# A change to a kernel

A Trainium2 kernel in Tile for eight cores. Each change is traced through the code before it is run; then its result is given, and at the end why.

## The inputs

From the reference program:

~~~python
kernel_name = 'mk_adaln_d1_jaxref_r8_5e3a0b'
~~~

The reference program's inputs, by name, type and shape, before any split over the cores:

~~~text
L0_attn_x: bfloat16 [4, 1024, 128]
L0_attn_W_q: bfloat16 [128, 128]
L0_attn_W_k: bfloat16 [128, 128]
L0_attn_W_v: bfloat16 [128, 128]
L0_attn_W_o: bfloat16 [128, 128]
L0_ffn_sg: bfloat16 [352, 128]
L0_ffn_su: bfloat16 [352, 128]
L0_ffn_sd: bfloat16 [128, 352]
L0_ffn_rg: bfloat16 [7, 352, 128]
L0_ffn_ru: bfloat16 [7, 352, 128]
L0_ffn_rd: bfloat16 [7, 128, 352]
L0_ffn_wr: bfloat16 [7, 128]
L0_ffn_rb: bfloat16 [7]
L0_c: bfloat16 [4, 128]
L0_wmod: bfloat16 [128, 768]
~~~

## The kernel

This version passes the check below.

~~~python
import numpy as np
import ml_dtypes
import concourse.bass as bass
import concourse.tile as tile
from concourse import mybir
BF = mybir.dt.bfloat16
F32 = mybir.dt.float32
I32 = mybir.dt.int32
U32 = mybir.dt.uint32
ALU = mybir.AluOpType
ACT = mybir.ActivationFunctionType
AX = mybir.AxisListType
NT = 22
I_DIM = 352
EPS = 1e-5
def input_shard_spec():
    return {
        "L0_attn_x": (("core_a", "core_b"), None, None),
        "L0_c": (("core_a", "core_b"), None),
    }
def _tables():
    bf = ml_dtypes.bfloat16
    d = 8
    inv = 10000.0 ** (-2.0 * np.arange(4, dtype=np.float64) / d)
    pos = np.arange(1024, dtype=np.float64)
    ang = pos[None, :] * inv[:, None]
    cos = np.cos(ang)
    sin = np.sin(ang)
    ck = np.zeros((128, 1024))
    sk = np.zeros((128, 1024))
    for p in range(128):
        i = (p % 8) // 2
        ck[p] = cos[i]
        sk[p] = -sin[i] if p % 2 == 0 else sin[i]
    tok = np.arange(1792)
    tok = tok // 128 * 128 + tok % 64 * 2 + tok % 128 // 64
    cp_, sp_ = ck[:, tok[:1024]], sk[:, tok[:1024]]
    ktab = np.concatenate([cp_[:, :512], sp_[:, :512], cp_[:, 512:], sp_[:, 512:]], axis=1).astype(bf)
    sc = 1.0 / np.sqrt(8.0)
    qtab = np.zeros((2, 128, 128 + 512 * 2))
    k = np.arange(128)[:, None]
    i = np.arange(64)[None, :]
    j = tok[None, :]
    kk = tok[:128, None]
    mrow = np.zeros((2, 128, 1792))
    for par in range(2):
        mrow[par] = np.where(j <= 2 * k + par + 768, 0.0, -1e30)
        qtab[par, :, 0:64] = np.where(kk <= 2 * i + par, 0.0, -30000.0)
        qtab[par, :, 64:128] = np.where(kk <= 2 * i + par, 1.0, 0.0)
        for g in range(2):
            sl = slice(512 * g + par, 512 * g + 512, 2)
            qtab[par, :, 128 + 512 * g : 384 + 512 * g] = ck[:, sl] * sc
            qtab[par, :, 384 + 512 * g : 640 + 512 * g] = sk[:, sl] * sc
    qtab = qtab.astype(bf)
    cst = np.zeros((128, 128 + 128 + 16 + 8))
    cst[:, 0:128] = np.eye(128)
    for p in range(128):
        cst[p ^ 1, 128 + p] = 1.0
        cst[p, 256 + p // 8] = 1.0
    cst[:, 272:280] = np.arange(8)[None, :]
    return ktab, qtab, cst.astype(bf), mrow.astype(bf)
def kernel(tc, ins, outs):
    nc = tc.nc
    out = outs[0]
    V, S, G, T = nc.vector, nc.scalar, nc.gpsimd, nc.tensor
    ktab_np, qtab_np, cst_np, mrow_np = _tables()
    mrow_d = nc.inline_tensor(mrow_np, name="mrow")
    ktab_d = nc.inline_tensor(ktab_np, name="ktab")
    qtab_d = nc.inline_tensor(qtab_np, name="qtab")
    cst_d = nc.inline_tensor(cst_np, name="cst")
    x_in = ins["L0_attn_x"]
    with (
        tc.sbuf_pool(name="const", bufs=1) as cp,
        tc.sbuf_pool(name="work", bufs=2) as wp,
        tc.sbuf_pool(name="pp", bufs=8) as pp,
        tc.psum_pool(name="acc", bufs=1) as ap,
        tc.psum_pool(name="aux", bufs=1) as xp,
        tc.tile_pool(name="dram", bufs=2, space=bass.MemoryType.DRAM) as dp,
    ):
        NOSYNC = mybir.DependencyInfo(mybir.DependencyClass.NoSync, mybir.DependencyReason.DATA)
        def after(a, b):
            tc.add_manual_dep(a.ins, b.ins.name, NOSYNC, reason="order")
        def aux(shape, dt=F32, name="aux"):
            return xp.tile(shape, dt, tag="aux", name=name)
        zz = cp.tile([128, 288], BF, name="zz")
        V.memset(zz[:], 0.0)
        hp_cm = tc.psum_pool(name="hp", bufs=6)
        hp = hp_cm.__enter__()
        def head(shape, dt=F32, name="head"):
            return hp.tile(shape, dt, tag="hp", name=name)
        wmt = head([128, 512], name="warm")
        def warm(n):
            for _ in range(n):
                T.matmul(wmt[:, 0:256], zz[:, 0:128], zz[:, 0:256], start=True, stop=True)
        with tc.manual_schedule(engines={mybir.EngineType.PE}):
            parp = T.snap(T.partition_id() % 2)
            warm(11)
        xt = cp.tile([128, 2, 2, 2, 128], BF, name="xt")
        xv = x_in[0, :, :].rearrange("(f k p j) d -> f k p j d", f=2, k=2, j=2)
        cst = cp.tile([128, 280], BF, name="cst")
        cT = cp.tile([128, 1], BF, name="cT")
        wmod = cp.tile([128, 768], BF, name="wmod")
        wnat = cp.tile([128, 4, 128], BF, name="wnat")
        ktab = cp.tile([128, 2, 2, 512], BF, name="ktab")
        qtab = cp.tile([128, 1152], BF, name="qtab")
        xq = cp.tile([128, 4, 128], BF, name="xq")
        gT = cp.tile([128, 1, NT * 128], BF, name="gT")
        uT = cp.tile([128, 1, NT * 128], BF, name="uT")
        dnat = cp.tile([128, NT * 128], BF, name="dnat")
        dsc = cp.tile([128, NT * 128], BF, name="dsc")
        dT = cp.tile([128, NT, 128], BF, name="dT")
        usp = cp.tile([128, 12, 128], BF, name="usp")
        wr = cp.tile([16, 128], BF, name="wr")
        rb = cp.tile([128, 8], BF, name="rb")
        epst = cp.tile([128, 1], F32, name="epst")
        V.memset(epst[:], EPS)
        V.memset(wr[:], 0.0)
        V.memset(rb[:], -1e30)
        sp = nc.sync
        S.preload_act_table_set("natural_log_exp_and_others")
        wn = ["L0_attn_W_q", "L0_attn_W_k", "L0_attn_W_v", "L0_attn_W_o"]
        ktv = ktab_d[:, :].rearrange("p (f c t) -> p f c t", f=2, c=2)
        sp.dma_start(out=xt[:, 0], in_=xv[0].rearrange("k p j d -> p k j d"))
        sp.dma_start(out=cT[:], in_=ins["L0_c"][:, :].rearrange("o d -> d o"))
        sp.dma_start(out=cst[:], in_=cst_d[:, :])
        sp.dma_start(out=wnat[:, 1, :], in_=ins[wn[1]][:, :])
        sp.dma_start(out=wmod[:, 0:256], in_=ins["L0_wmod"][:, 0:256])
        sp.dma_start(out=wnat[:, 0, :], in_=ins[wn[0]][:, :])
        sp.dma_start(out=ktab[:, 0, :, :], in_=ktv[:, 0, :, :])
        sp.dma_start(out=wnat[:, 2, :], in_=ins[wn[2]][:, :])
        apar = S.snap(S.partition_id() % 2)
        S.dma_start(out=qtab[:, 0:640], in_=qtab_d[bass.ds(apar, 1), :, 0:640].squeeze(0))
        pid = sp.partition_id()
        par = sp.snap(pid % 2)
        sp.dma_start(out=wmod[:, 256:768], in_=ins["L0_wmod"][:, 256:768])
        sp.dma_start(out=xt[:, 1], in_=xv[1].rearrange("k p j d -> p k j d"))
        sp.dma_start(out=ktab[:, 1, :, :], in_=ktv[:, 1, :, :])
        sp.dma_start(out=qtab[:, 640:1152], in_=qtab_d[bass.ds(par, 1), :, 640:1152].squeeze(0))
        sp.dma_start(out=wnat[:, 3, :], in_=ins[wn[3]][:, :])
        xqv = x_in[0, :, :].rearrange("(b p two) d -> two p b d", two=2, p=128)
        sp.dma_start(out=xq[:], in_=xqv[bass.ds(par, 1), :, :, :].squeeze(0))
        sp.dma_start(out=wr[0:7, :], in_=ins["L0_ffn_wr"][:, :])
        sp.dma_start(out=rb[:, 0:7], in_=ins["L0_ffn_rb"][:].unsqueeze(0).to_broadcast([128, 7]))
        sp.dma_start(out=dnat[:, 0:352], in_=ins["L0_ffn_sd"][:, :])
        sp.dma_start(
            out=dnat[:, 352:2816].rearrange("h (e i) -> h e i", e=7),
            in_=ins["L0_ffn_rd"][:, :, :].rearrange("e h i -> h e i"),
        )
        for t, s_, r_ in ((gT, "L0_ffn_sg", "L0_ffn_rg"), (uT, "L0_ffn_su", "L0_ffn_ru")):
            sp.dma_start_transpose(out=t[:, :, 0:352], in_=ins[s_][:, :])
            sp.dma_start_transpose(out=t[:, :, 352:2816], in_=ins[r_][:, :, :].rearrange("e i h -> (e i) h"))
        ident = cst[:, 0:128]
        perm = cst[:, 128:256]
        hmask = cst[:, 256:272]
        iota8 = cst[:, 272:280]
        mhalf = cp.tile([128, 4], F32, name="mhalf")
        G.memset(mhalf[:], -0.5)
        einv = cp.tile([128, 2], F32, name="einv")
        G.memset(einv[:], float(np.exp(-1.0)))
        hmf = cp.tile([128, 16], F32, name="hmf")
        G.tensor_copy(hmf[:], hmask)
        hmx = cp.tile([128, 16, 256], BF, name="hmx")
        G.tensor_copy(hmx[:], hmask.unsqueeze(2).to_broadcast([128, 16, 256]))
        maskd = qtab[:, 0:64]
        keep = qtab[:, 64:128]
        sg = cp.tile([128, 3], F32, name="sg")
        sc = cp.tile([128, 2], BF, name="sc")
        mod = cp.tile([128, 6], F32, name="mod")
        modc = cp.tile([128, 4], F32, name="modc")
        def mod_part(i0, i1):
            pm = aux([128, 512], name="pm")
            for i in range(i0, i1):
                T.matmul(pm[:, 2 * i : 2 * i + 2], wmod[:, i * 128 : i * 128 + 128], sc[:], start=True, stop=True)
            return pm
        def mod_sum(pm, i0, i1):
            V.tensor_reduce(mod[:, i0:i1], pm[:, 2 * i0 : 2 * i1].rearrange("p (i t) -> p i t", t=2), AX.X, ALU.add)
        pws = [ap.tile([128, 2, 128], BF, tag="acc", name="pw")] + [head([128, 2, 128], BF, name="pw") for _ in range(2)]
        wT = cp.tile([128, 5, 128], BF, name="wT")
        def wtrans(j):
            for i in range(1 if j == 2 else 2):
                T.transpose(pws[j][:, i, :], wnat[:, (1, 0, 2)[j], :], perm if i else ident)
        def wcopy(j):
            n = 1 if j == 2 else 2
            S.activation(wT[:, 2 * j : 2 * j + n, :], pws[j][:, 0:n, :], ACT.Copy)
        hT = cp.tile([128, 1024], BF, name="hT")
        kT = cp.tile([128, 1024], BF, name="kT")
        vau = cp.tile([128, 8, 16, 9], BF, name="vau")
        qm = cp.tile([128, 16, 2, 256], BF, name="qm")
        pz4 = [cp.tile([128, 4, 256], BF, name=f"pz4_{i}") for i in range(3)]
        pz16 = [cp.tile([128, 16, 128], BF, name=f"pz16_{i}") for i in range(2)]
        G.memset(vau[:], 1.0)
        for t in pz4 + pz16:
            G.memset(t[:, :, 0:64], 0.0)
        q3 = [cp.tile([128, 256], BF, name=f"q3_{hf}") for hf in range(2)]
        xh = [cp.tile([128, 4, 128], BF, name=f"xh_{hf}") for hf in range(2)]
        xf = [xt[:, hf].rearrange("p k j d -> p (k j) d") for hf in range(2)]
        mvs = [cp.tile([128, 4, 2], F32, name=f"mv_{hf}") for hf in range(2)]
        rss = [cp.tile([128, 4], F32, name=f"rs_{hf}") for hf in range(2)]
        def stats(hf):
            st = wp.tile([128, 4, 6], F32, name="st")
            for k in range(4):
                V.bn_stats(st[:, k, :], xf[hf][:, k, :])
            for k in range(4):
                V.bn_aggr(mvs[hf][:, k, :], st[:, k, :])
        def xhat(hf, k):
            V.tensor_scalar(xh[hf][:, k, :], xf[hf][:, k, :], mvs[hf][:, k, 0:1], rss[hf][:, k : k + 1], ALU.subtract, ALU.mult)
        def hT_out(hf, k):
            return hT[:, hf * 512 + k * 256 : hf * 512 + k * 256 + 256].rearrange("p (h j t) -> p j h t", h=2, j=2)
        def ptv(a):
            return a.rearrange("p j (h t) -> p j h t", h=2)
        def two(wi, rhs, pa_, pb_):
            T.matmul(pa_, wT[:, wi, :], rhs, start=True, stop=True)
            T.matmul(pb_, wT[:, wi + 1, :], rhs, start=True, stop=True)
        def rope(pa_, pb_, tc_, ts_, dst):
            t1 = wp.tile([128, 256], BF, name="t1")
            t2 = wp.tile([128, 256], BF, name="t2")
            V.tensor_tensor(t1[:], pa_, tc_, ALU.mult)
            V.tensor_tensor(t2[:], pb_, ts_, ALU.mult)
            return V.tensor_tensor(dst, t1[:], t2[:], ALU.add)
        def krhs(hf, k):
            c = hf * 512 + k * 256
            tb = ktab[:, hf, :, k * 256 : k * 256 + 256]
            return hT[:, c : c + 256], tb[:, 0, :], tb[:, 1, :], kT[:, c : c + 256]
        def qrhs(hf):
            o = 128 + 512 * hf
            return hT[:, hf * 512 : hf * 512 + 512].rearrange("p (k j t) -> p k j t", k=4, j=2)[:, :, bass.ds(parp, 1), :].squeeze(2), qtab[:, o : o + 256], qtab[:, o + 256 : o + 512], q3[hf][:]
        def kpart(hf, k):
            pb = aux([128, 2, 256], name="pk")
            r, tc_, ts_, dst = krhs(hf, k)
            two(0, r, pb[:, 0, :], pb[:, 1, :])
            rope(pb[:, 0, :], pb[:, 1, :], tc_, ts_, dst)
        def mask(hf, h, n=1, c=0, w=256):
            if n == 1:
                return V.tensor_scalar(qm[:, h, hf, :], q3[hf][:], hmask[:, h : h + 1], None, ALU.mult)
            return V.tensor_tensor(
                qm[:, h : h + n, hf, c : c + w],
                q3[hf][:, c : c + w].unsqueeze(1).to_broadcast([128, n, w]),
                hmx[:, h : h + n, 0:w],
                ALU.mult,
            )
        def vmm(hf):
            pv = aux([128, 4, 128], name="pv")
            for k in range(4):
                T.matmul(pv[:, k, :], hT[:, hf * 512 + k * 128 : hf * 512 + k * 128 + 128], wT[:, 4, :], start=True, stop=True)
            return vau[:, hf * 4 : hf * 4 + 4, :, 0:8], pv[:].rearrange("p k (h d) -> p k h d", d=8)
        def front0():
            stats(0)
            S.activation(sg[:, 0:1], cT[:], ACT.Exp, scale=-1.0)
            S.activation(sg[:, 1:2], sg[:, 0:1], ACT.Ln, bias=1.0)
            S.activation(sg[:, 2:3], sg[:, 1:2], ACT.Exp, scale=-1.0)
            V.tensor_tensor(sg[:, 0:1], sg[:, 2:3], cT[:], ALU.mult)
            V.tensor_copy(sc[:, 0:1], sg[:, 0:1])
            V.tensor_tensor(sc[:, 1:2], sg[:, 0:1], sc[:, 0:1], ALU.subtract)
            rr = wp.tile([128, 4], F32, name="rr")
            S.activation(rr[:], mvs[0][:, :, 1], ACT.Ln, bias=epst[:, 0:1])
            S.activation(rss[0][:], rr[:], ACT.Exp, scale=-0.5)
            wtrans(0)
            pm = mod_part(0, 2)
            mr = wp.tile([128, 1], F32, name="mr")
            V.scalar_tensor_tensor(mr[:], mvs[0][:, 3, 0:1], -1.0, rss[0][:, 3:4], ALU.mult, ALU.mult)
            S.activation(xh[0][:, 3, :], xf[0][:, 3, :], ACT.Identity, scale=rss[0][:, 3:4], bias=mr[:])
            wcopy(0)
            pts = [head([128, 2, 128], BF, name="pt")[:] for _ in range(2)]
            xhat(0, 0)
            mod_sum(pm, 0, 2)
            xhat(0, 1)
            V.tensor_scalar(modc[:, 0:1], mod[:, 1:2], 1.0, None, ALU.add)
            xhat(0, 2)
            for k in range(4):
                T.transpose(pts[k // 2][:, k % 2, :], xh[0][:, k, :], ident)
                if k == 1:
                    wtrans(1)
                    wcopy(1)
            V.tensor_scalar(hT_out(0, 0), ptv(pts[0]), modc[:, 0:1], mod[:, 0:1], ALU.mult, ALU.add)
            S.activation(hT_out(0, 1), ptv(pts[1]), ACT.Identity, scale=modc[:, 0:1], bias=mod[:, 0:1])
            warm(3)
            pk = [head([128, 256], name="pk")[:] for _ in range(4)]
            kr, kc, ks, kd = krhs(0, 0)
            two(0, kr, pk[0], pk[1])
            warm(1)
            qr, qc, qs, qd = qrhs(0)
            two(2, qr, pk[2], pk[3])
            t = [wp.tile([128, 256], BF, name=f"hr{i}", bufs=1) for i in range(4)]
            V.tensor_tensor(t[0][:], pk[0], kc, ALU.mult)
            wtrans(2)
            S.activation(t[1][:], pk[1], ACT.Copy)
            S.activation(t[3][:], pk[3], ACT.Copy)
            wcopy(2)
            dst, src = vmm(0)
            V.tensor_tensor(t[2][:], pk[2], qc, ALU.mult)
            V.tensor_tensor(t[1][:], t[1][:], ks, ALU.mult)
            V.tensor_tensor(t[3][:], t[3][:], qs, ALU.mult)
            V.tensor_tensor(kd, t[0][:], t[1][:], ALU.add)
            V.tensor_tensor(qd, t[2][:], t[3][:], ALU.add)
            S.activation(qm[:, 3, 0, :], q3[0][:], ACT.Copy, scale=hmf[:, 3:4])
            S.activation(dst, src, ACT.Copy)
            warm(4)
            for h in range(3):
                mask(0, h)
            for h in (4, 8, 12):
                mask(0, h, 4)
        def front1():
            stats(1)
            rr = wp.tile([128, 4], F32, name="rr")
            V.tensor_scalar_add(rr[:], mvs[1][:, :, 1], EPS)
            G.tensor_tensor(rss[1][:], rr[:], mhalf[:], ALU.pow)
            yield
            for k in range(4):
                xhat(1, k)
            yield
            ptb = aux([128, 4, 128], BF, name="pt")
            for k in range(4):
                T.transpose(ptb[:, k, :], xh[1][:, k, :], ident)
            for k in range(2):
                V.tensor_scalar(hT_out(1, k), ptv(ptb[:, 2 * k : 2 * k + 2, :]), modc[:, 0:1], mod[:, 0:1], ALU.mult, ALU.add)
            yield
            pb = aux([128, 2, 256], name="pk")
            r, tc_, ts_, dst = qrhs(1)
            two(2, r, pb[:, 0, :], pb[:, 1, :])
            rope(pb[:, 0, :], pb[:, 1, :], tc_, ts_, dst)
            yield
            for h in (0, 8):
                mask(1, h, 8, 0, 128)
            yield
            kpart(1, 0)
            yield
            dst, src = vmm(1)
            V.tensor_copy(dst, src)
            yield
            for h in (0, 8):
                mask(1, h, 8, 128, 128)
                yield
        cnt = {"z4": 0, "z16": 0}
        last_exp = [None]
        jobs = []
        for seg, (Q0, W, kts) in enumerate(((0, 256, (0, 1, 3, 2)), (256, 128, (0, 1, 2, 4, 5, 3)), (384, 128, (0, 1, 2, 3, 6, 7, 4, 5)))):
            for kt in kts:
                w = W - max(0, 64 * kt - Q0)
                nh = 2 * (512 // w)
                for h0 in range(0, 16, nh):
                    jobs.append((seg, Q0, W, kt, h0, nh, w))
        first = {seg: min(i for i, j in enumerate(jobs) if j[0] == seg) for seg in range(3)}
        accs = {}
        def post(ji):
            seg, Q0, W, kt, h0, nh, w = jobs[ji]
            return 64 * kt >= Q0 and (seg > 0 or w == 64)
        def score(ji):
            seg, Q0, W, kt, h0, nh, w = jobs[ji]
            nb = nh // 2
            g, qo = Q0 // 256, Q0 % 256
            scp = big([128, 2, 512], name="scp")
            diag = 64 * kt >= Q0 and not post(ji)
            bias = []
            for a in range(2 if diag else 0):
                bias.append(T.matmul(
                    scp[:, a, 0 : nb * w].rearrange("p (b c) -> p b c", b=nb)[:, :, 0:64],
                    ident,
                    maskd.unsqueeze(1).to_broadcast([128, nb, 64]),
                    start=True, stop=False, skip_group_check=True,
                ))
            for i in range(nh):
                mm = T.matmul(
                    scp[:, i // nb, (i % nb) * w : (i % nb) * w + w],
                    kT[:, kt * 128 : kt * 128 + 128],
                    qm[:, h0 + i, g, qo + W - w : qo + W],
                    start=not diag, stop=True, skip_group_check=diag,
                )
                if diag:
                    after(mm, bias[i // nb])
            return scp
        def expo(ji, scp):
            seg, Q0, W, kt, h0, nh, w = jobs[ji]
            nb = nh // 2
            odd = (W - w) % 128 == 64
            pad = 64 if odd else 0
            if odd:
                if nh == 4:
                    P = pz4[cnt["z4"] % 3]
                    cnt["z4"] += 1
                else:
                    P = pz16[cnt["z16"] % 2]
                    cnt["z16"] += 1
            else:
                P = pp.tile([128, nh, w], BF, tag="P", name="P")
            last_exp[0] = S.activation(
                P[:, :, pad : pad + w].rearrange("p (a b) c -> p a b c", a=2),
                scp[:, :, 0 : nb * w].rearrange("p a (b c) -> p a b c", b=nb),
                ACT.Exp,
            )
            return P
        def mask_post(ji, P):
            if post(ji):
                seg, Q0, W, kt, h0, nh, w = jobs[ji]
                pad = 64 if (W - w) % 128 == 64 else 0
                pd = P[:, :, pad : pad + 64]
                V.tensor_tensor(pd, pd, keep.unsqueeze(1).to_broadcast([128, nh, 64]), ALU.mult)
        def pv(ji, P):
            seg, Q0, W, kt, h0, nh, w = jobs[ji]
            nblk = W // 128
            if ji == first[seg]:
                accs[seg] = [ap.tile([128, 512], F32, tag="acc", name="acc"), None]
            acc, z0 = accs[seg]
            cb = (W - w) // 128 * 128
            for i in range(nh):
                for b in range(cb // 128, nblk):
                    a0 = b * 144 + (h0 + i) * 9
                    mm = T.matmul(
                        acc[:, a0 : a0 + 9],
                        P[:, i, 128 * b - cb : 128 * b - cb + 128],
                        vau[:, kt, h0 + i, :],
                        start=z0 is None, stop=False, skip_group_check=True,
                    )
                    if z0 is None:
                        accs[seg][1] = z0 = mm
                    else:
                        after(mm, z0)
        def attention(hooks):
            N = len(jobs)
            sc = {0: score(0), 1: score(1)}
            Ps = {}
            for ji in range(N + 1):
                if ji < N:
                    Ps[ji] = expo(ji, sc.pop(ji))
                    if ji + 2 < N:
                        sc[ji + 2] = score(ji + 2)
                for jo in sorted(Ps):
                    if jo <= ji - 1 - (2 * post(jo) or jo == first[jobs[jo][0]]) or (jo < ji and ji == N) or (jo < ji and jobs[ji][0] != jobs[jo][0]):
                        pv(jo, Ps.pop(jo))
                for h in hooks.get(ji, ()):
                    h()
                if ji < N:
                    mask_post(ji, Ps[ji])
        wrT = cp.tile([128, 8], F32, name="wrT")
        woT = cp.tile([128, 1, 128], BF, name="woT")
        identf = cp.tile([128, 128], F32, name="identf")
        wrbs = []
        def late_mod():
            mod_sum(mod_part(2, 6), 2, 6)
            G.tensor_scalar(modc[:, 1:2], mod[:, 4:5], 1.0, None, ALU.add)
            gs = cp.tile([128, 2], F32, name="gs")
            gg = cp.tile([128, 2], F32, name="gg")
            gv = mod[:].rearrange("p (a b) -> p a b", b=3)[:, :, 2]
            G.tensor_scalar(gs[:], gv, 0.0, 2.0, ALU.is_ge, ALU.mult)
            G.tensor_scalar(gs[:], gs[:], -1.0, None, ALU.add)
            G.tensor_tensor(gg[:], gs[:], gv, ALU.mult)
            G.tensor_scalar(gg[:], gg[:], 0.25, None, ALU.max)
            G.tensor_tensor(modc[:, 2:4], gg[:], gs[:], ALU.mult)
            wos = cp.tile([128, 128], BF, name="wos")
            G.tensor_scalar(wos[:], wnat[:, 3, :], modc[:, 2:3], None, ALU.mult)
            sp.dma_start_transpose(out=woT[:], in_=wos[:])
            G.tensor_copy(identf[:], ident)
            wrb = cp.tile([128, 1, 16], BF, name="wrb")
            sp.dma_start_transpose(out=wrb[:], in_=wr[:])
            wrbs.append(wrb)
        def late_u():
            G.memset(usp[:], 0.0)
            for i, (t, o) in enumerate(((2, 96), (5, 64), (8, 32), (13, 96), (16, 64), (19, 32))):
                G.tensor_copy(usp[:, 2 * i, 0:o], uT[:, 0, t * 128 : t * 128 + o])
                G.tensor_copy(usp[:, 2 * i + 1, o:128], uT[:, 0, t * 128 + o : t * 128 + 128])
        def late_d():
            V.tensor_copy(wrT[:], wrbs[0][:, 0, 0:8])
            V.tensor_scalar(dsc[:], dnat[:], modc[:, 3:4], None, ALU.mult)
            sp.dma_start_transpose(out=dT[:], in_=dsc[:])
        res = {}
        x1a = cp.tile([128, 4, 128], F32, name="x1a")
        h2a = cp.tile([128, 4, 128], BF, name="h2a")
        h2wa = cp.tile([128, 7, 4, 128], BF, name="h2wa")
        oa = cp.tile([128, 4, 16, 8], BF, name="oa")
        wall = cp.tile([128, 7, 384], BF, name="wall")
        wstr = cp.tile([128, 6, 512], BF, name="wstr")
        def norm(acc, u0, nb):
            av = acc[:, 0 : nb * 144].rearrange("p (b h e) -> p b h e", b=nb, e=9)
            rec = wp.tile([128, nb, 16], F32, name="rec")
            V.reciprocal(rec[:], av[:, :, :, 8])
            V.tensor_tensor(oa[:, u0 : u0 + nb], av[:, :, :, 0:8], rec[:].unsqueeze(3).to_broadcast([128, nb, 16, 8]), ALU.mult)
        def chain(u0, nb, late=False, dyn=False):
            bs = range(nb)
            us = bass.ds(u0, 1) if dyn else slice(u0, u0 + nb)
            o, x1, h2, h2w, xq_ = oa[:, us], x1a[:, us], h2a[:, us], h2wa[:, :, us], xq[:, us]
            po = aux([128, nb, 128], BF, name="po")
            for b in bs:
                T.transpose(po[:, b, :], o[:, b, :, :].rearrange("p h d -> p (h d)"), ident)
            oT = wp.tile([128, nb, 128], BF, name="oT")
            V.tensor_copy(oT[:], po[:])
            yield
            pa = aux([128, nb, 128], name="pa")
            for b in bs:
                T.matmul(pa[:, b, :], oT[:, b, :], woT[:, 0, :], start=True, stop=True)
            V.tensor_tensor(x1, pa[:], xq_, ALU.add)
            st = wp.tile([128, nb, 6], F32, name="st2")
            mv = wp.tile([128, nb, 2], F32, name="mv2")
            ve = wp.tile([128, nb], F32, name="ve2")
            for b in bs:
                V.bn_stats(st[:, b, :], x1[:, b, :])
            for b in bs:
                V.bn_aggr(mv[:, b, :], st[:, b, :])
            V.tensor_scalar_add(ve[:], mv[:, :, 1], EPS)
            y = wp.tile([128, nb], F32, name="y2")
            G.tensor_tensor(y[:], ve[:], mhalf[:, 0:nb], ALU.pow)
            yield
            xh = wp.tile([128, nb, 128], F32, name="xh2")
            for b in bs:
                V.tensor_scalar(xh[:, b, :], x1[:, b, :], mv[:, b, 0:1], y[:, b : b + 1], ALU.subtract, ALU.mult)
            yield
            p2 = aux([128, nb, 128], F32, name="p2")
            for b in bs:
                T.transpose(p2[:, b, :], xh[:, b, :], identf[:])
            h2f = wp.tile([128, nb, 128], F32, name="h2f")
            V.tensor_scalar(h2f[:], p2[:], modc[:, 1:2], mod[:, 3:4], ALU.mult, ALU.add)
            V.tensor_scalar(h2, p2[:], modc[:, 1:2], mod[:, 3:4], ALU.mult, ALU.add)
            yield
            pl = aux([128, nb, 8], name="pl")
            for b in bs:
                T.matmul(pl[:, b, :], h2f[:, b, :], wrT[:], start=True, stop=True)
            lg = wp.tile([128, nb, 8], F32, name="lg")
            V.tensor_tensor(lg[:], pl[:], rb[:].unsqueeze(1).to_broadcast([128, nb, 8]), ALU.add)
            m8 = wp.tile([128, nb, 8], F32, name="m8")
            i8 = wp.tile([128, nb, 8], U32, name="i8")
            for b in bs:
                V.max(m8[:, b, :], lg[:, b, :])
            dl = wp.tile([128, nb], F32, name="dl")
            V.tensor_tensor(dl[:], m8[:, :, 0], m8[:, :, 1], ALU.subtract)
            th = wp.tile([128, nb], F32, name="th")
            if not late:
                G.tensor_tensor(th[:], einv[:, 0:nb], dl[:], ALU.pow)
            for b in bs:
                V.max_index(i8[:, b, :], m8[:, b, :], lg[:, b, :])
            idf = wp.tile([128, nb, 2], F32, name="idf")
            V.tensor_copy(idf[:], i8[:, :, 0:2])
            yield
            ws = wp.tile([128, nb, 2], F32, name="ws")
            if not late:
                V.tensor_scalar_add(dl[:], th[:], 1.0)
                V.reciprocal(ws[:, :, 0], dl[:])
                V.tensor_tensor(ws[:, :, 1], ws[:, :, 0], th[:], ALU.mult)
            else:
                S.activation(th[:], dl[:], ACT.Tanh, scale=0.5)
                G.tensor_scalar(ws[:, :, 0], th[:], 0.5, 0.5, ALU.mult, ALU.add)
                G.tensor_scalar(ws[:, :, 1], th[:], -0.5, 0.5, ALU.mult, ALU.add)
            wa = wp.tile([128, nb, 8], F32, name="wa")
            wb = wp.tile([128, nb, 8], F32, name="wb")
            wt = wp.tile([128, nb, 8], BF, name="wt")
            E = G if late else V
            for b in bs:
                E.tensor_scalar(wa[:, b, :], iota8, idf[:, b, 0:1], ws[:, b, 0:1], ALU.is_equal, ALU.mult)
                E.tensor_scalar(wb[:, b, :], iota8, idf[:, b, 1:2], ws[:, b, 1:2], ALU.is_equal, ALU.mult)
            E.tensor_tensor(wt[:, :, 1:8], wa[:, :, 0:7], wb[:, :, 0:7], ALU.add)
            if not late:
                E.memset(wt[:, :, 0:1], 1.0)
                yield
                pw = aux([8, nb, 128], BF, name="pwt")
                for b in bs:
                    T.transpose(pw[:, b, :], wt[:, b, :], ident)
                wtT = wp.tile([8, nb * 128], BF, name="wtT")
                V.tensor_copy(wtT[:], pw[:].rearrange("e b t -> e (b t)"))
                dw = dp.tile([8, nb * 128], BF, name="dw")
                sp.dma_start(out=dw[:], in_=wtT[:])
                c0, n = (0, 128) if dyn else (u0 * 128, nb * 128)
                dst = wp.tile([128, 6, 128], BF, name="wtmp", bufs=1) if dyn else wstr
                if not dyn:
                    sp.dma_start(out=wall[:, :, c0 : c0 + n], in_=dw[1:8, :].unsqueeze(0).to_broadcast([128, 7, n]))
                for k, o_ in enumerate((96, 64, 32)):
                    for p0, p1, e in ((0, o_, k), (o_, 128, k + 1)):
                        sp.dma_start(
                            out=dst[p0:p1, k : k + 4 : 3, c0 : c0 + n],
                            in_=dw[e : e + 5 : 4, :].unsqueeze(0).to_broadcast([p1 - p0, 2, n]),
                        )
                if dyn:
                    V.tensor_copy(wstr[:].rearrange("p s (u t) -> p u s t", t=128)[:, us].squeeze(1), dst[:])
                else:
                    yield
                    for e0, e1 in ((0, 1), (1, 3), (3, 5), (5, 7)):
                        if e0 == 3:
                            yield
                        G.tensor_tensor(h2w[:, e0:e1], wall[:, e0:e1, c0 : c0 + n].rearrange("p e (b t) -> p e b t", b=nb), h2.unsqueeze(1).to_broadcast([128, e1 - e0, nb, 128]), ALU.mult)
            for e0 in range(0, 7 if late or dyn else 0, 8 // nb):
                yield
                ne = min(8 // nb, 7 - e0)
                pb = aux([128, 8 // nb, nb, 128], BF, name="pb")
                for e in range(ne):
                    for b in bs:
                        T.transpose(pb[:, e, b, :], wt[:, b, e0 + e + 1 : e0 + e + 2].to_broadcast([128, 128]), ident)
                V.tensor_tensor(
                    h2w[:, e0 : e0 + ne],
                    pb[:, 0:ne],
                    h2.unsqueeze(1).to_broadcast([128, ne, nb, 128]),
                    ALU.mult,
                )
            yield
        straddle = {t: i for i, t in enumerate((2, 5, 8, 13, 16, 19))}
        def up(dst, t, u0, n):
            nb = n // 128
            h2 = h2a[:, u0 : u0 + nb].rearrange("p b t -> p (b t)")
            h2w = h2wa[:, :, u0 : u0 + nb].rearrange("p e b t -> p e (b t)")
            e = t * 128 // I_DIM
            ps = [(e, uT[:, 0, t * 128 : t * 128 + 128])]
            if t in straddle and u0 < 3:
                ps = [(0, ps[0][1])]
            elif t in straddle:
                i = straddle[t]
                ps = [(e, usp[:, 2 * i, :]), (e + 1, usp[:, 2 * i + 1, :])]
            p = None
            for k, (e, w_) in enumerate(ps):
                r = h2 if e == 0 else h2w[:, e - 1, :]
                mm = T.matmul(dst, w_, r, start=(k == 0), stop=(k == len(ps) - 1))
                if p is not None:
                    after(mm, p)
                p = mm
        def gu(ts, u0, cols, ns):
            n = len(ts)
            ps = big([128, 2, n, cols], name="gu")
            h2 = h2a[:, u0 : u0 + cols // 128].rearrange("p b t -> p (b t)")
            for i, t in enumerate(ts):
                T.matmul(ps[:, 0, i, :], gT[:, 0, t * 128 : t * 128 + 128], h2, start=True, stop=True)
            for i, t in enumerate(ts):
                up(ps[:, 1, i, :], t, u0, cols)
            return ps
        def glu(ps, ts, u0, cols, ns, copy):
            n = len(ts)
            sl = wp.tile([128, n, cols], BF, tag="sl", name="sl", bufs=4)
            S.activation(sl[:], ps[:, 0], ACT.Silu)
            if ns:
                s0 = straddle[ts[0]]
                V.tensor_tensor(sl[:, 0:ns], sl[:, 0:ns], wstr[:, s0 : s0 + ns, u0 * 128 : u0 * 128 + cols], ALU.mult)
            hm = wp.tile([128, n, cols], BF, tag="hm", name="hm", bufs=5)
            src = ps[:, 1]
            if copy:
                ub = wp.tile([128, n, cols], BF, tag="ub", name="ub", bufs=3)
                S.activation(ub[:], src, ACT.Copy)
                src = ub[:]
            V.tensor_tensor(hm[:], src, sl[:], ALU.mult)
            return hm
        chunks = [(ts, 0, 256, 2 * (ts[0] in (2, 8, 16))) for ts in ((0,), (1, 3), (2, 5), (4, 6), (7, 9), (8, 13), (10, 11), (12, 14), (16, 19), (15, 17), (18, 20), (21,))]
        chunks += [(ts, 2, 128, ns) for ts, ns in (((0, 1, 3, 4), 0), ((2, 5, 8, 13), 4), ((6, 7, 9, 10), 0), ((16, 19, 11, 12), 2), ((14, 15, 17, 18), 0), ((20, 21), 0))]
        chunks += [(tuple(range(t, min(t + 4, NT))), 3, 128, 0) for t in range(0, NT, 4)]
        copies = {i for i, c in enumerate(chunks) if c[3]} | {6, 10, 14, 17, 19}
        pre = []
        def ffn(hooks):
            acc = ap.tile([128, 512], F32, tag="acc", name="dn")
            z = [None]
            hms = {}
            def down(i):
                ts, u, cols, ns = chunks[i]
                hm = hms.pop(i)
                for k, t in enumerate(ts):
                    for b in range(cols // 128):
                        a0 = (u + b) * 128
                        mm = T.matmul(acc[:, a0 : a0 + 128], hm[:, k, b * 128 : b * 128 + 128], dT[:, t, :], start=z[0] is None, stop=False, skip_group_check=True)
                        if z[0] is None:
                            z[0] = mm
                        else:
                            after(mm, z[0])
                if ts[-1] == NT - 1:
                    w = cols // 128
                    y = wp.tile([128, cols], BF, name=f"y{u}")
                    V.tensor_tensor(y[:], acc[:, u * 128 : u * 128 + cols], x1a[:, u : u + w].rearrange("p b d -> p (b d)"), ALU.add)
                    for b in range(w):
                        send(u + b, y[:, b * 128 : b * 128 + 128])
            for i, (ts, u, cols, ns) in enumerate(chunks):
                hms[i] = glu(pre[i], ts, u, cols, ns, i in copies)
                for h in hooks.get(i, ()):
                    h()
                if len(pre) < len(chunks):
                    pre.append(gu(*chunks[len(pre)]))
                for j in sorted(hms):
                    if j < i or (u < 3 and not ns):
                        down(j)
            down(len(chunks) - 1)
        ov = out[:, :, :].rearrange("b (q p two) d -> q p b two d", q=4, p=128, two=2)
        def send(q, y):
            ev = cp.tile([128, 8, 128], BF, name=f"every{q}")
            with tc.collective(replica_groups=[list(range(8))], shared_outs=[ev[:]], sems=1) as cc:
                (recv,) = cc.sems
                cc.remote_dma_broadcast_einops(ev[:], y, remote_sem=recv, repeat="R p d -> S p R d")
                cc.wait_inc(recv, 16, acquire=[ev[:]])
            nc.sync.dma_start(out=ov[q], in_=ev[:].rearrange("p (b two) d -> p b two d", two=2))
        ENG = {mybir.EngineType.PE, mybir.EngineType.Activation}
        ENG = ENG | {mybir.EngineType.DVE}
        DV = {mybir.EngineType.DVE, mybir.EngineType.Pool}
        m1 = tc.manual_schedule(engines=(ENG - DV) | {mybir.EngineType.Pool})
        m1.__enter__()
        m2 = tc.manual_schedule(engines=ENG | DV)
        m2.__enter__()
        front0()
        f1 = front1()
        def step():
            next(f1, None)
        hp_cm.__exit__(None, None, None)
        sc_pool_cm = tc.psum_pool(name="scp", bufs=3, reuse_waits="tile")
        bp = sc_pool_cm.__enter__()
        def big(shape, dt=F32, name="big"):
            return bp.tile(shape, dt, tag="big", name=name)
        def drain(gen):
            for _ in gen or ():
                pass
        flag = cp.tile([1, 1], I32, name="flag")
        onesf = cp.tile([16, 1], F32, name="onesf")
        G.memset(onesf[:], 1.0)
        sq = cp.tile([128, 1536], BF, name="sq")
        def squares():
            V.tensor_tensor(sq[:, 0:256], q3[0][:], q3[0][:], ALU.mult)
            V.tensor_tensor(sq[:, 256:512], q3[1][:], q3[1][:], ALU.mult)
            V.tensor_tensor(sq[:, 512:1024], kT[:, 0:512], kT[:, 0:512], ALU.mult)
        def squares2():
            V.tensor_tensor(sq[:, 1024:1536], kT[:, 512:1024], kT[:, 512:1024], ALU.mult)
        def guard():
            ps = aux([128, 12, 16], name="ps")
            for i in range(12):
                T.matmul(ps[:, i, :], sq[:, i * 128 : i * 128 + 128], hmask, start=True, stop=True)
            nm = cp.tile([128, 2, 16], F32, name="nmx")
            pv = ps[:].rearrange("p t h -> p h t")
            V.tensor_reduce(nm[:, 0, :], pv[:, :, 0:4], AX.X, ALU.max)
            V.tensor_reduce(nm[:, 1, :], pv[:, :, 4:12], AX.X, ALU.max)
            yield
            pt = aux([16, 2, 128], name="pnt")
            for i in range(2):
                T.transpose(pt[:, i, :], nm[:, i, :], identf[:])
            mq = cp.tile([16, 4], F32, name="mq")
            V.tensor_reduce(mq[:, 0:2], pt[:], AX.X, ALU.max)
            V.tensor_tensor(mq[:, 2:3], mq[:, 0:1], mq[:, 1:2], ALU.mult)
            V.tensor_scalar(mq[:, 3:4], mq[:, 2:3], 75.0 * 75.0, None, ALU.is_le)
            yield
            pc = aux([1, 1], name="pc")
            T.matmul(pc[:], mq[:, 3:4], onesf[:], start=True, stop=True)
            V.tensor_copy(flag[:], pc[:])
        gd = guard()
        def slow():
            bm = wp.tile([128, 1792], BF, name="bm", bufs=1)
            sp.dma_start(out=bm[:], in_=mrow_d[bass.ds(par, 1)].squeeze(0))
            qf = qm[:].rearrange("p h g c -> p (h g c)")
            with tc.For_i(0, 4) as u:
                with tc.For_i(0, 16) as h:
                    off = h * 512 + u * 128
                    ss = wp.tile([128, 1024], F32, name="ss", bufs=1)
                    for c in (0, 512):
                        sc_ = aux([128, 512], name="ssc")
                        T.matmul(sc_[:], qf[:, bass.ds(off, 128)], kT[:, c : c + 512], start=True, stop=True)
                        V.tensor_tensor(ss[:, c : c + 512], sc_[:], bm[:, bass.ds(768 + c - u * 256, 512)], ALU.add)
                    nm = wp.tile([128, 2], F32, name="nm", bufs=1)
                    V.tensor_reduce(nm[:, 0:1], ss[:], AX.X, ALU.max)
                    V.tensor_scalar(nm[:, 1:2], nm[:, 0:1], -1.0, None, ALU.mult)
                    pr = wp.tile([128, 1024], BF, name="pr", bufs=1)
                    S.activation(pr[:], ss[:], ACT.Exp, bias=nm[:, 1:2])
                    pt = aux([128, 1024], BF, name="spt")
                    for c in range(0, 1024, 128):
                        T.transpose(pt[:, c : c + 128], pr[:, c : c + 128], ident)
                    pts = wp.tile([128, 1024], BF, name="pts", bufs=1)
                    V.tensor_copy(pts[:], pt[:])
                    so = aux([128, 9], name="so")
                    for kt in range(8):
                        T.matmul(so[:], pts[:, kt * 128 : kt * 128 + 128], vau[:, kt, bass.ds(h, 1), :].squeeze(1), start=(kt == 0), stop=(kt == 7))
                    V.reciprocal(nm[:, 0:1], so[:, 8:9])
                    V.tensor_scalar(oa[:, bass.ds(u, 1), bass.ds(h, 1), :].rearrange("p a b d -> p (a b d)"), so[:, 0:8], nm[:, 0:1], None, ALU.mult)
                drain(chain(u, 1, dyn=True))
        ch = {}
        def start(seg, u0, nb):
            norm(accs[seg][0], u0, nb)
            if seg < 2:
                ch[seg] = chain(u0, nb)
        def c0():
            next(ch[0], None)
        def c1():
            next(ch[1], None)
        def gs():
            next(gd, None)
        okv = []
        def fpre():
            pre.append(gu(*chunks[len(pre)]))
        def c2():
            next(ch[2], None)
        def load():
            okv.append(nc.values_load(flag[0:1, 0:1]))
        b1, b2, N = first[1], first[2], len(jobs)
        hooks = {
            0: [step],
            1: [lambda: kpart(0, 1)],
            2: [late_mod],
            3: [step],
            4: [step],
            5: [step],
            6: [step],
            7: [step, late_u],
            8: [squares],
            9: [step],
            b1: [lambda: start(0, 0, 2)],
            b1 + 1: [late_d],
            b1 + 2: [c0],
            b1 + 3: [c0, step],
            b1 + 4: [lambda: kpart(1, 1)],
            b1 + 6: [c0, step],
            b1 + 8: [c0],
            b1 + 10: [c0, squares2],
            b2: [lambda: start(1, 2, 1)],
            b2 + 1: [c0],
            b2 + 2: [c1],
            b2 + 3: [c0],
            b2 + 4: [c1],
            b2 + 5: [gs],
            b2 + 6: [c0, c1],
            b2 + 7: [gs],
            b2 + 8: [c1],
            b2 + 10: [gs],
            b2 + 11: [c1],
            b2 + 13: [c1, load, c0, fpre],
            N: [lambda: start(2, 3, 1), c1, fpre, fpre],
        }
        attention(hooks)
        drain(ch[0])
        drain(f1)
        drain(gd)
        m2.__exit__(None, None, None)
        with tc.If(okv[0] < 16):
            slow()
        ch[2] = chain(3, 1, late=True)
        ffn({1: [c2], 3: [c2], 5: [c1, c1], 6: [c2], 7: [c2], 9: [c2], 11: [c2], 13: [c2]})
        drain(ch[1])
        drain(ch[2])
        m1.__exit__(None, None, None)
        sc_pool_cm.__exit__(None, None, None)
~~~

## The check

Each version is built for the chip and then run in the instruction-level simulator with its race detector on. The run must end, and the outputs must be finite and agree with the reference within bounds. A version can fail by a data race, a semaphore race, a deadlock, NaN or inf, wrong values, a read of memory that it has not written, or a refusal by the build. The simulator fills memory that was never written with NaN and refuses most reads of bytes that still belong to an earlier tile. Tile gives a tile its slot at its first write; tiles of one tag take their slots in the order in which the code first writes them, while other ready work may be reordered; a deadlock over slots is found when the kernel is built.

## Change 1, to the kernel above

~~~diff
--- before.py
+++ after.py
@@ -608,7 +608,7 @@
                 p = mm
         def gu(ts, u0, cols, ns):
             n = len(ts)
-            ps = big([128, 2, n, cols], name="gu")
+            ps = (aux if ts == (0,) else big)([128, 2, n, cols], name="gu")
             h2 = h2a[:, u0 : u0 + cols // 128].rearrange("p b t -> p (b t)")
             for i, t in enumerate(ts):
                 T.matmul(ps[:, 0, i, :], gT[:, 0, t * 128 : t * 128 + 128], h2, start=True, stop=True)
@@ -630,11 +630,11 @@
                 src = ub[:]
             V.tensor_tensor(hm[:], src, sl[:], ALU.mult)
             return hm
-        chunks = [(ts, 0, 256, 2 * (ts[0] in (2, 8, 16))) for ts in ((0,), (1, 3), (2, 5), (4, 6), (7, 9), (8, 13), (10, 11), (12, 14), (16, 19), (15, 17), (18, 20), (21,))]
+        chunks = [(ts, 0, 256, 2 * (ts in ((2, 5), (8, 13), (16, 19)))) for ts in ((0,), (1,), (3, 4), (2, 5), (6, 7), (9, 10), (8, 13), (11, 12), (14, 15), (16, 19), (17, 18), (20, 21))]
         chunks += [(ts, 2, 128, ns) for ts, ns in (((0, 1, 3, 4), 0), ((2, 5, 8, 13), 4), ((6, 7, 9, 10), 0), ((16, 19, 11, 12), 2), ((14, 15, 17, 18), 0), ((20, 21), 0))]
         chunks += [(tuple(range(t, min(t + 4, NT))), 3, 128, 0) for t in range(0, NT, 4)]
-        copies = {i for i, c in enumerate(chunks) if c[3]} | {6, 10, 14, 17, 19}
-        pre = []
+        copies = {i for i, c in enumerate(chunks) if c[3]} | {5, 10, 14, 17, 19}
+        pre = {}
         def ffn(hooks):
             acc = ap.tile([128, 512], F32, tag="acc", name="dn")
             z = [None]
@@ -661,7 +661,7 @@
                 for h in hooks.get(i, ()):
                     h()
                 if len(pre) < len(chunks):
-                    pre.append(gu(*chunks[len(pre)]))
+                    fpre(len(pre))
                 for j in sorted(hms):
                     if j < i or (u < 3 and not ns):
                         down(j)
@@ -764,8 +764,8 @@
         def gs():
             next(gd, None)
         okv = []
-        def fpre():
-            pre.append(gu(*chunks[len(pre)]))
+        def fpre(i):
+            pre[i] = gu(*chunks[i])
         def c2():
             next(ch[2], None)
         def load():
@@ -801,8 +801,8 @@
             b2 + 8: [c1],
             b2 + 10: [gs],
             b2 + 11: [c1],
-            b2 + 13: [c1, load, c0, fpre],
-            N: [lambda: start(2, 3, 1), c1, fpre, fpre],
+            b2 + 13: [c1, load, c0, lambda: fpre(1)],
+            N: [lambda: start(2, 3, 1), c1, lambda: fpre(2), lambda: fpre(0), lambda: fpre(3)],
         }
         attention(hooks)
         drain(ch[0])
~~~

### Trace

1. The diff in order.
 - `gu`: the tile for `ts == (0,)` comes from `aux` (pool `xp`, tag "aux", bufs=1) instead of `big` (tag "big", bufs=3).
 - `chunks`: the twelve chunks at u0=0 are regrouped, with `ns` set by exact tuple.
 - `copies`: index 6 becomes 5.
 - `pre`: a list becomes a dict keyed by chunk.
 - `ffn`: `fpre(len(pre))` replaces the append.
 - `fpre(i)`: takes an index.
 - Hooks: b2+13 calls `fpre(1)`; hook N calls `fpre(2)`, `fpre(0)`, `fpre(3)`.

2. Shape of the new aux tile. For chunk 0, n=1 and cols=256, so the tile is [128, 2, 1, 256] fp32, 2*256*4 = 2048 bytes per partition. That is one bank, the same as `aux([128, 512])`. The banks are acc 1, aux 1 and big 3*2 = 6, 8 in all, which is PSUM's count in the Trainium skill's page on the Partial Sum Buffer. The two matmuls write separate columns with `start=True, stop=True`, and each group is closed at once. Space and operands close.

3. Does the regrouping cover every t once? The tuples hold 0; 1; 3,4; 2,5; 6,7; 9,10; 8,13; 11,12; 14,15; 16,19; 17,18; 20,21, which is 0 to 21 without a repeat. The straddling tiles 2, 5, 8, 13, 16, 19 lie exactly in the three tuples with ns=2. `s0 = straddle[ts[0]]` gives 0, 2, 4, and `wstr[:, s0 : s0 + 2]` fits each pair. `ts[-1] == NT - 1` holds for the u0=0 group only at (20, 21), its last chunk, so y is formed after all of its downs. The values close.

4. Index bookkeeping. Before `ffn`, `pre` holds keys 1, 2, 0, 3, so len is 4. At i=0 the call is `fpre(4)`, at i=1 `fpre(5)`, and so on until len equals `len(chunks)`. Every `pre[i]` exists when `glu(pre[i], ...)` reads it. `fpre` is defined after `ffn` but before `ffn` is called. This closes.

5. Hook trips. Segment 2 has kts 0,1,2,3,6,7,4,5. Only kt=7 has w = 128-64 = 64, with nh=16 and one job; the other seven have w=128 and nh=8, two jobs each. N = b2 + 15, so b2+13 is a real job. At ji = b2+13, `ji + 2 < N` is false, so no score claims a big slot after `fpre(1)`. Big slots then go to chunks 1, 2, 3. In the code before, chunks 0, 1, 2 filled them.

6. Does `fpre(4)` at i=0 block? It needs chunk 1's slot, released by `glu(pre[1], ...)` at i=1, one trip later in the code. PE stands at `gu(4)`. Chunk 1's Silu on ACT and its multiply on DVE need `gu(1)`, finished long before, plus free sl and hm slots (bufs 4 and 5). `down(0)` sits behind `gu(4)` on PE, but `glu(1)` takes a second hm slot and does not need it. DVE work of `c2` comes after `glu(1)` in the code. No cycle is seen here.

7. Lifetime of the aux tile. It is first written at hook N, in `fpre(0)`. Its readers are in `glu(pre[0], ...)` at i=0 of `ffn`: `S.activation(sl[:], ps[:, 0], ACT.Silu)` and `V.tensor_tensor(hm[:], src, sl[:], ALU.mult)`, as 0 is not in `copies`. Until that multiply is done, the only aux slot is taken. Which aux tiles are first written in between?

8. The drains first. `chain(0, 2)` has yields after oT, pow, xh, h2, idf, the memset, the wstr DMAs, e0==3 and the end: nine. `c0` runs at b1+2, +3, +6, +8, +10, b2+1, +3, +6, +13: nine. `drain(ch[0])` therefore writes no aux tile. `front1` yields nine times (six before the V copy's yield is counted, then that one and two masks) and `step` is called nine times; nothing is left.

9. Correction to the count in step 8: `front1` yields after pow, xhat, hT, q, masks, kpart, vmm and two masks, which is nine in all; the conclusion stands. `guard` has two yields and `gs` is called at b2+5, +7, +10, so it has ended. `chain(2, 1)` has had seven calls by hook N, the seventh at `c1` before `fpre(0)`; its two remaining parts are Pool multiplies without aux. The drains close.

10. Then the runtime branch.
 - `with tc.If(okv[0] < 16): slow()` stands between `attention` and `ffn`.
 - Inside it, `slow` runs `sc_ = aux([128, 512], name="ssc")`, and `T.matmul(sc_[:], ...)` is its first write. `spt`, `so` and the tiles of `chain(u, 1, dyn=True)` follow on the same tag.
 - Tag "aux" has one slot, and that slot holds chunk 0's tile. So `ssc` needs the release of that tile, which needs the Silu and the multiply of `glu(pre[0], ...)`.
 - Both of these are written after the If.

11. Can the Silu or the multiply move in front of the If? An If is scheduled as one unit, with no outside instruction interleaved. `m1 = tc.manual_schedule(engines=(ENG - DV) | {Pool})` keeps PE, Activation and Pool in code order across this region, and `m1` is closed only after `ffn`. `slow` has an ACT instruction, `S.activation(pr[:], ss[:], ACT.Exp, ...)`, so the Silu stays behind the block on ACT. The multiply needs `sl`, so it stays behind too. The cycle is: `ssc` waits for the release of chunk 0's tile; the release waits for the Silu; the Silu waits behind the If; the If contains `ssc`.

12. Does it matter that the branch is normally not taken? The slots are allocated while the kernel is built, and the block is traced either way, so the allocation for `ssc` must be satisfied in the schedule whatever the flag is at run time. In the code before, the tiles held over the If were three big ones, and `slow` takes no big tile; its aux uses found the slot free.

13. Remaining places. `c2` at i=1 writes `po` on aux after `glu(pre[0], ...)` at i=0, so it would find a release. Moving chunk 0 behind chunk 2 in hook N only alters PE order. `copies` at 5 changes which chunk's up half is copied by ACT, with the same values up to the bf16 rounding of `ub`. None adds a fault.

14. Weighing. One fault is found and it is independent of timing: the single aux slot is held across a block that itself needs it. The slot cycle should be met when the kernel is built, before any instruction runs, so no wrong value or race can come first. The forecast is a deadlock over the aux slot.

Verdict before the run: it deadlocks (chance of passing: 4 in 100).

### Result

The version deadlocked.

~~~text
concourse.bass_interp.DeadlockException: Deadlock detected!
Tile ssc_1397 (needed by I-1369, BassTileConditionalBlock from kernel.py::812) is waiting for a slot of tag 'aux' of pool 'aux' (bufs=1); all of that tag's slots are held by gu_1360.
If the tiles on a line above must be live at the same time, raise bufs= for their tag or give some of them another tag.
Core 0, ins I-1502, InstActivation from kernel.py::621 deadlocked waiting for instruction I-1369, BassTileConditionalBlock from kernel.py::812 to start in instruction I-1502
Core 0, ins I-1504, InstTensorTensor from kernel.py::631 deadlocked waiting for instruction I-1502, InstActivation from kernel.py::621 to complete in instruction I-1504
Core 0, ins I-1506, InstMatmult from kernel.py::614 deadlocked waiting for instruction I-1451, InstTensorScalarPtr from kernel.py::510 to complete in instruction I-1506
Core 0, ins I-1506, InstMatmult from kernel.py::614 deadlocked waiting for instruction I-1369, BassTileConditionalBlock from kernel.py::812 to start in instruction I-1506
Core 0, ins I-1507, InstMatmult from kernel.py::614 deadlocked waiting for instruction I-1451, InstTensorScalarPtr from kernel.py::510 to complete in instruction I-1507
Core 0, ins I-1507, InstMatmult from kernel.py::614 deadlocked waiting for instruction I-1506, InstMatmult from kernel.py::614 to start in instruction I-1507
Core 0, ins I-1508, InstMatmult from kernel.py::605 deadlocked waiting for instruction I-1499, InstTensorTensor from kernel.py::583 to complete in instruction I-1508
Core 0, ins I-1508, InstMatmult from kernel.py::605 deadlocked waiting for instruction I-1506, InstMatmult from kernel.py::614 to start in instruction I-1508
Core 0, ins I-1508, InstMatmult from kernel.py::605 deadlocked waiting for instruction I-1507, InstMatmult from kernel.py::614 to start in instruction I-1508
Core 0, ins I-1509, InstMatmult from kernel.py::605 deadlo
~~~

## Trying a fix

Steps 10 to 12 found this fault: `gu_1360` is chunk 0's aux tile, `ssc_1397` the first aux tile inside block I-1369, and Silu I-1502 waits for that block. `fpre(0)` in hook N must come after the If; its slot is then free for `slow()`.

~~~diff
--- before.py
+++ after.py
@@ -803,5 +803,5 @@
             b2 + 11: [c1],
             b2 + 13: [c1, load, c0, lambda: fpre(1)],
-            N: [lambda: start(2, 3, 1), c1, lambda: fpre(2), lambda: fpre(0), lambda: fpre(3)],
+            N: [lambda: start(2, 3, 1), c1, lambda: fpre(2), lambda: fpre(3)],
         }
         attention(hooks)
@@ -812,4 +812,5 @@
         with tc.If(okv[0] < 16):
             slow()
+        fpre(0)
         ch[2] = chain(3, 1, late=True)
         ffn({1: [c2], 3: [c2], 5: [c1, c1], 6: [c2], 7: [c2], 9: [c2], 11: [c2], 13: [c2]})
~~~

No aux tile is live over the If, and chunks 1, 2, 3 keep the big slots, so `len(pre)` is still 4 before `ffn`. The new lookahead makes `gu(4)` wait for `glu(1)`, written later; ACT and DVE can reach it with hm slots to spare. Chunk 12 is formed at i=8 after `c1, c1`, and chunk 18 at i=14 after the last `c2`. A hidden slot-order fault is the remaining risk. Chance of passing: 85 in 100.

The patched version passed the check.

The run confirms that the build ends and that `gu(4)`, written before `glu(1)`, makes no cycle; it was not run on a chip. The patch cures the fault and gives up chunk 0's matmuls before the If. "`fpre(0)` in hook N must come after the If" is too strong: by the code, its tile could stay there in `acc`, which `slow` does not use and whose slot is free after `start(2, 3, 1)`.

## Why change 1 failed

The rule, from the code and the message: tiles that hold every slot of a tag cannot all stay live across a block that allocates from that tag and that the last readers of each must follow. Here the tag has one slot, so one tile is enough. Before the change, the `gu` tiles held over the If were all in `big`, a tag from which `slow` takes nothing, and the aux slot was free for the block.

On a chip. The build stops while the instructions are being ordered, so no program exists and nothing reaches a chip.

The trace in hindsight. The forecast was right, by the real cause; steps 10 and 11 decided it, and both hold. The word "Correction" in step 9 mends nothing: step 8's parenthesis already gives nine yields for `front1`, the six before vmm, then vmm and two masks, and `step` stands in nine hooks.

Step 6's finding about `fpre(4)` was left open by the failing run. The patched version keeps that order, with `fpre(4)` at i=0, and passes, so the finding stands.

To carry over. When a change moves a tile to a one-slot tag, list every tile of that tag first written between its first write and its last read, including those inside an If that is rarely taken.
